# A change to a kernel

A Trainium2 kernel in raw Bass. Each change is traced through the code before it is run; then its result is given, and at the end why.

## The inputs

The reference program's inputs, by name, type and shape:

~~~text
x: float32 [4, 512, 256]
ctx_768: float32 [4, 1601, 192]
L0_attn_Wq: float32 [256, 256]
L0_attn_Wk: float32 [256, 256]
L0_attn_Wv: float32 [256, 256]
L0_attn_Wo: float32 [256, 256]
L0_attn_gamma: float32 [16]
L0_attn_beta: float32 [16]
L0_xattn_Wq: float32 [256, 512]
L0_xattn_Wk: float32 [192, 512]
L0_xattn_Wv: float32 [192, 512]
L0_xattn_Wo: float32 [512, 256]
L0_xattn_bo: float32 [256]
L0_ffn_gate_w: float32 [8, 256]
L0_ffn_w1: float32 [8, 512, 256]
L0_ffn_w2: float32 [8, 256, 512]
L0_ffn_w3: float32 [8, 512, 256]
~~~

## The kernel

This version passes the check below. Parts that the changes do not touch are left out, as marked.

~~~python
import concourse.bass as bass
from concourse import mybir
from contextlib import ExitStack
B, T, D = 4, 512, 256
P = 128
NT = T // P
KC = D // P
SH, SF = 16, 16
L, C = 1601, 192
XH, XD = 8, 64
INNER = XH * XD
E, FF = 8, 512
# ... lines 13 to 16 left out
PAIRS = XH // 2
NL = (L + P - 1) // P
LROWS = [min(P, L - P * j) for j in range(NL)]
TOP = 2
RW = D + 2
SLOTS_E = B * T
NBLK = TOP * B * T // P + E - 1
NBT = NBLK + 1
BW = 402
BSTART = [0, 400, 800, L - BW]
BEDGE = [0, 402, 802, 1202, L]
NB = len(BSTART)
def decoder_layer(nc, x, xt, ctxt, wqkv, wo_s, gamma, beta, wq, wk, wv, wo_x, bo, gate, w1, w3, w2, out):
# ... lines 30 to 34 left out
    ctx = ExitStack()
    with ctx:
        def sem(name):
            return ctx.enter_context(nc.semaphore(name))
        def keep(name, shape, dt=f32):
            return ctx.enter_context(nc.sbuf_tensor(name, shape, dt))
        def stage_buffers(stack):
            return lambda name, shape, dt=f32: stack.enter_context(nc.sbuf_tensor(name, shape, dt))
# ... lines 43 to 52 left out
        PS = ctx.enter_context(nc.psum_tensor("PS", [P, 8, 512], f32))
        both = ExitStack()
        sx = stage_buffers(both)
        WQh, WQl = sx("WQh", [P, KC, INNER], f32r), sx("WQl", [P, KC, INNER], f32r)
        WKh, WKl = sx("WKh", [P, 2, INNER], f32r), sx("WKl", [P, 2, INNER], f32r)
        WVh, WVl = sx("WVh", [P, 2, INNER], f32r), sx("WVl", [P, 2, INNER], f32r)
        WOh, WOl = sx("WOh", [P, PAIRS, D], f32r), sx("WOl", [P, PAIRS, D], f32r)
        st = ExitStack()
        ss = stage_buffers(st)
        raw = ss("raw", [P, 4, 1024])
        WSh, WSl = ss("WSh", [P, KC, 4 * D], f32r), ss("WSl", [P, KC, 4 * D], f32r)
        xt_raw = ss("xt_raw", [P, KC, T])
        xt_h, xt_l = ss("xt_h", [P, KC, T], f32r), ss("xt_l", [P, KC, T], f32r)
        cen = ss("cen", [P, 2, 2 * D])
        feat = ss("feat", [P, NT, 2 * D])
        Vn = ss("Vn", [P, NT, D])
        g_mean = ss("g_mean", [P, 2, 32])
        g_var = ss("g_var", [P, 2, 32])
        g_sd = ss("g_sd", [P, 2, 32])
        g_rs = ss("g_rs", [P, 2, 32])
        g_t = ss("g_t", [P, 2, 32])
        QX = ss("QX", [P, NT, SH, 4, SF], f32r)
        KX = ss("KX", [P, NT, SH, 4, SF], f32r)
        qT = ss("qT", [P, 2, 2, T], f32r)
        kT = ss("kT", [P, 2, 4, T], f32r)
        A = ss("A", [P, 8, T])
        VS = ss("VS", [P, NT, SH, 2 * SF])
        osb = ss("osb", [P, 2, T])
        den = ss("den", [P, NT * 4])
        rden = ss("rden", [P, NT * 4])
        y = ss("y", [P, NT, D])
        y_h, y_l = ss("y_h", [P, KC, T], f32r), ss("y_l", [P, KC, T], f32r)
        st.close()
        xs_ = ExitStack()
        sxx = stage_buffers(xs_)
        first = ExitStack()
        c_first = stage_buffers(first)("c_first", [P, 2, L])
# ... lines 90 to 99 stand in the diff
        Cc = sxx("Cc", [P, L], f32r)
        V = sxx("V", [P, NL, INNER])
        KH, KL = sxx("KH", [P, 2, L], f32r), sxx("KL", [P, 2, L], f32r)
        QH, QL = sxx("QH", [P, 2, T], f32r), sxx("QL", [P, 2, T], f32r)
        MR = sxx("MR", [P, 2, T], f32r)
# ... lines 105 to 118 stand in the diff
        xs_.close()
        both.close()
        fs = ExitStack()
        sf = stage_buffers(fs)
        u32, i32 = mybir.dt.uint32, mybir.dt.int32
        W13 = sf("W13", [P, E, 2, KC, FF])
        W2 = sf("W2", [P, E, FC, D])
        x2T = sf("x2T", [P, KC, B * T])
        G = sf("G", [P, KC, E])
        ones = sf("ones", [P, P])
        upper = sf("upper", [P, P])
        lower = sf("lower", [P, E, E])
        upto = sf("upto", [P, E, E])
        ramp = sf("ramp", [P, 5, P], i32)
        region = sf("region", [P, NT, E])
        fills = sf("fills", [P, E, P // E])
        place = sf("place", [P, NBT])
        number = sf("number", [P, NBT])
        S8 = sf("S8", [P, B * NT, E])
        cmp = sf("cmp", [P, NT, E, E])
        cmp2 = sf("cmp2", [P, NT, E, E])
        rank = sf("rank", [P, NT, E])
        smax = sf("smax", [P, NT])
        sh = sf("sh", [P, 2, NT, E])
        ex = sf("ex", [P, 2, NT, E])
        pick = sf("pick", [P, NT, TOP, E])
        taken = sf("taken", [P, NT, E])
        ahead_of = sf("ahead_of", [P, NT + 1, E])
        pos = sf("pos", [P, NT, E])
        pk = sf("pk", [P, NT, TOP, E])
        slot_f = sf("slot_f", [P, NT, TOP])
        slot_u = sf("slot_u", [P, TOP, B * NT], u32)
# ... lines 151 to 170 left out
        XBT = sf("XBT", [P, 2, KC, P])
# ... lines 172 to 179 left out
        Y = nc.dram_tensor("Y", (B * T * TOP, D), f32, kind="Internal").ap()
        fs.close()
        def bank(k, n=512, rows=P):
            return PS[0:rows, k, 0:n]
        def as32(ap):
            return ap.bitcast(f32)
        def hold(eng, s, value):
            eng.wait_ge(s, value)
            eng.nop(nofuse=True)
        def split3(pe, o, lh, ll, rh, rl, first, last):
            pe.matmul(o, lh, rh, start=first, stop=False)
            pe.matmul(o, lh, rl, start=False, stop=False)
            return pe.matmul(o, ll, rh, start=False, stop=last)
        ld_q, ld_w = sem("ld_q"), sem("ld_w")
        ld_w2 = sem("ld_w2")
        ld_x = sem("ld_x")
        ld_xt = sem("ld_xt")
        const_pool = sem("const_pool")
        const_dve = sem("const_dve")
        w_hi = sem("w_hi")
        w_lo = sem("w_lo")
        xt_hi, xt_lo = sem("xt_hi"), sem("xt_lo")
        qk_mm, v_mm = sem("qk_mm"), sem("v_mm")
        v_out, vs_ok = sem("v_out"), sem("vs_ok")
        cch, vch, fch = sem("cch"), sem("vch"), sem("fch")
        nch = sem("nch")
        lch = sem("lch")
        cen_ok, sq_ok, var_ok, sd_ok, fn_ok, nrm_ok, gm_ok, feat_ok = (sem(n) for n in (
            "cen_ok", "sq_ok", "var_ok", "sd_ok", "fn_ok", "nrm_ok", "gm_ok", "feat_ok"))
        hi_ok, lo_ok = sem("hi_ok"), sem("lo_ok")
        tq_mm, tk_mm, qT_ok, kT_ok = sem("tq_mm"), sem("tk_mm"), sem("qT_ok"), sem("kT_ok")
        sc_mm, sqr_ok, mask_ok, av_mm = sem("sc_mm"), sem("sqr_ok"), sem("mask_ok"), sem("av_mm")
        osb_ok, ot_mm, y_ok, yt_mm, yh_ok, yl_ok = (sem(n) for n in (
            "osb_ok", "ot_mm", "y_ok", "yt_mm", "yh_ok", "yl_ok"))
        o_mm, res_ok = sem("o_mm"), sem("res_ok")
        lnv_ok, lnr_ok, x1_ok = sem("lnv_ok"), sem("lnr_ok"), sem("x1_ok")
        ld_bo = sem("ld_bo")
        xconst = sem("xconst")
        ld_c = sem("ld_c")
        c_hi, c_lo = sem("c_hi"), sem("c_lo")
        xs_ok, xb_ok = sem("xs_ok"), sem("xb_ok")
        misc_mm, misc_hi, misc_ok = sem("misc_mm"), sem("misc_hi"), sem("misc_ok")
        mx_mm, mx_ok, hmax_ok = sem("mx_mm"), sem("mx_ok"), sem("hmax_ok")
        st_mm, exp_ok, pv_mm = sem("st_mm"), sem("exp_ok"), sem("pv_mm")
        pa_ok, o_ok = sem("pa_ok"), sem("o_ok")
        rec_ok, head_ok, oh_ok, ol_ok = sem("rec_ok"), sem("head_ok"), sem("oh_ok"), sem("ol_ok")
        xln_ch, xlnv_ok, xlnr_ok, x2_ok = sem("xln_ch"), sem("xlnv_ok"), sem("xlnr_ok"), sem("x2_ok")
        ld_z = sem("ld_z")
        ld_g, ld_y = sem("ld_g"), [sem(f"ld_y{k}") for k in range(B)]
        ld_e, w_ok = [sem(f"ld_e{k}") for k in range(2)], sem("w_ok")
        iota_ok, low_ok, tok_ok = sem("iota_ok"), sem("low_ok"), sem("tok_ok")
        ft_mm, ft_ok, gs_mm, s8_ok, rt_sh, rt_ex, route = (sem(n) for n in ("ft_mm", "ft_ok", "gs_mm", "s8_ok", "rt_sh", "rt_ex", "route"))
        taken_ok, rk_mm, ct_mm, slot_ok, sc_ok, tab_ok = (sem(n) for n in (
            "taken_ok", "rk_mm", "ct_mm", "slot_ok", "sc_ok", "tab_ok"))
        xb_in = [sem(f"xb_in{k}") for k in range(3)]
        y_sc = [sem(f"y_sc{k}") for k in range(3)]
        xt_mm, xc_ok, h1_mm, h3_mm, silu_ok, hm_ok = (sem(n) for n in (
            "xt_mm", "xc_ok", "h1_mm", "h3_mm", "silu_ok", "hm_ok"))
        hT_mm, hc_ok, dn_mm, ys_ok, goal_ch, goal_ok = (sem(n) for n in (
            "hT_mm", "hc_ok", "dn_mm", "ys_ok", "goal_ch", "goal_ok"))
        acc_ok = sem("acc_ok")
        fln_ch, flnv_ok, flnr_ok, x3_ok, st_out = (sem(n) for n in ("fln_ch", "flnv_ok", "flnr_ok", "x3_ok", "st_out"))
        def filled_times(j):
            return 16 * (j // 3 + 1)
        U = NL * PAIRS
# ... lines 245 to 291 stand in the diff
        PROLOGUE = [("xcopy",), ("ctx", 0), ("xt", 0), ("xt", 1), ("ctx", 1), ("ctx", 2), ("q", 0), ("ctx", 3)]
        for k in range(NB):
            PROLOGUE += [("k", 0, k)] + ([("max", 0, v) for v in range(NT * k - NT, NT * k)] if k >= 1 else [])
        PROLOGUE += [("max", 0, v) for v in range(NMX - NT, NMX)] + [("v", 0), ("mrow", 0)]
        EPILOGUE = [("ocopy", PAIRS - 1), ("total", PAIRS - 1)] + [("hout", PAIRS - 1, q) for q in range(HQ)] \
            + [("omul", PAIRS - 1), ("osplit", PAIRS - 1), ("wo", PAIRS - 1, 0), ("wo", PAIRS - 1, 1), ("stats",), ("rsqrt",), ("norm",)]
        ORDER = [(0, s) for s in PROLOGUE]
        for bb in range(B):
            ORDER += [(bb + d, s) for p in range(PAIRS) for j in range(NL) for d, s in beside(p, j, bb == 0, bb < B - 1)]
        ORDER += [(B - 1, s) for s in EPILOGUE]
        MISC = {bs: n for n, bs in enumerate(bs for bs in ORDER if bs[1][0] in ("xt", "q", "k", "v", "mrow", "total", "wo"))}
        HIGH = {bs: n for n, bs in enumerate(bs for bs in MISC if bs[1][0] in ("xt", "q", "k"))}
        NM, NH = (table[(2, ("q", 0))] - table[(1, ("q", 0))] for table in (MISC, HIGH))
        def misc(b, s):
            return MISC[(b, s)] if isinstance(b, int) else NM * b + (MISC[(1, s)] - NM)
        def highs(b, s):
            return HIGH[(b, s)] if isinstance(b, int) else NH * b + (HIGH[(1, s)] - NH)
        def before(b, p):
            return (b, p - 1) if p >= 1 else (b - 1, PAIRS - 1)
        def added(b, p, t):
            return ADDS * (PAIRS * b + p) + max(t, 1)
# ... lines 313 to 319 stand in the diff
            return BUFFER[2 * (v % 2)]
        USES = [(0, s, max_buffer(0, 0, s[2])) for s in PROLOGUE if s[0] == "max"] + [(0, ("scores", 0), score_buffer(0))]
        for bb in range(B):
            for u in range(U):
                if u + 1 < U or bb < B - 1:
                    USES.append((bb + (u + 1) // U, ("scores", (u + 1) % U), score_buffer((u + 1) % U)))
                USES += [(bb + d, s, max_buffer(bb + d, s[1], s[2])) for d, s in maxima(u // NL, u % NL, bb < B - 1)]
        LAST = {}
        for n, (bb, use, at) in enumerate(USES):
            earlier = [(eb, eu) for eb, eu, ea in USES[:n] if ea == at]
            LAST[(bb, use)] = earlier[-1] if earlier else None
        def buffer_read(eng, b, use):
            if isinstance(b, int):
                last = LAST[(b, use)]
            else:
                last = LAST[(2, use)]
                last = (b + last[0] - 2, last[1])
            if last is None:
                return
            lb, lu = last
            if lu[0] == "scores":
                eng.wait_ge(exp_ok, U * lb + lu[1] + 1)
            else:
                eng.wait_ge(mx_ok, NMX * (PAIRS * lb + lu[1]) + lu[2] + 1)
        SLOTS = QUADS * NT
        def alongside(n, first, more):
            rest = {0: [("back", 3), ("quad", 3)], 1: [("yt", 0)], 2: [("yt", 1)], 3: [("out", 0)],
                    4: [("out", 1)], 5: [("stats",)], 6: [("rsqrt",)], 7: [("norm",)]}
            own = {0: [("vs", 3)]}
            for g in range(QUADS - 1):
                if g >= 1:
                    own.setdefault(NT * g - 1, []).extend([("turn q", g + 1, 0), ("turn k", g + 1, 0)])
                own.setdefault(NT * g, []).extend([("turn q", g + 1, 1), ("turn k", g + 1, 1)])
# ... lines 353 to 360 left out
            return ([(-1, s) for s in rest.get(n, []) if not first] + [(0, s) for s in own.get(n, [])]
                    + ([(1, s) for s in ahead.get(n, [])] if more else [(0, s) for s in last.get(n, [])]))
        LATE = ("turn q", "turn k", "back", "quad", "yt", "out")
        def others_first(steps):
            return [ds for ds in steps if ds[1][0] not in LATE] + [ds for ds in steps if ds[1][0] in LATE]
        FEATURES = ("project qk", "project v", "centre", "variance", "normalise", "affine")
        OPENING = [("x",)] + [(kind, 0) for kind in FEATURES[0:3]]
        for i in range(NT):
            OPENING += [(kind, i + 1) for kind in FEATURES[0:3] if i + 1 < NT] + [(kind, i) for kind in FEATURES[3:]] \
                + ([("split", i - 1)] if i >= 1 else [])
        OPENING += [("split", NT - 1)] + [("vs", g) for g in range(3)] \
            + [("turn " + part, g, q) for g, q in ((0, 0), (0, 1), (1, 0)) for part in "qk"]
        CLOSING = [("back", 3), ("quad", 3), ("yt", 0), ("yt", 1), ("out", 0), ("out", 1), ("stats",), ("rsqrt",), ("norm",)]
        def started(b, n, least):
            return n >= least or not (isinstance(b, int) and b == 0)
        block = ctx.enter_context(nc.Block())
        @block.sync
        def _(sp):
            sp.dma_start(raw[:, 0:2, 0:3 * D], wqkv.rearrange("(c p) n -> p c n", p=P)).then_inc(ld_q, 16)
            sp.dma_start(gam[:, :], gamma.partition_broadcast(P)).then_inc(ld_w, 16)
            sp.dma_start(bet[:, :], beta.partition_broadcast(P)).then_inc(ld_w, 16)
            sp.dma_start(raw[:, 0:2, 3 * D:4 * D], wo_s.rearrange("(c p) n -> p c n", p=P)).then_inc(ld_w, 16)
            sp.dma_start(X[:, :, 0:D], x.rearrange("b (i p) d -> p (b i) d", p=P)).then_inc(ld_x, 16)
            sp.dma_start(raw[:, 2, :].rearrange("p (c n) -> p c n", c=KC),
                         wq.rearrange("(c p) n -> p c n", p=P)).then_inc(ld_w2, 16)
            sp.dma_start(raw[:, 3, :].rearrange("p (c n) -> p c n", c=PAIRS),
                         wo_x.rearrange("(c p) n -> p c n", p=P)).then_inc(ld_w2, 16)
            sp.dma_start(bo_t[:, :], bo.partition_broadcast(P)).then_inc(ld_bo, 16)
            sp.wait_ge(w_lo, 2)
            for k, w in ((0, wk), (1, wv)):
                sp.dma_start(raw[:, k, 0:INNER], w[0:P, :]).then_inc(ld_w2, 16)
                for half in range(2):
                    sp.dma_start(raw[64 * half:64 * half + 64, k, INNER:], w[P:C, :]).then_inc(ld_w2, 16)
            with sp.Fori(1, B) as b:
                hold(sp, xt_lo, b)
# ... lines 396 to 402 stand in the diff
                sp.dma_start(raw_context(b, k)[:, 0, :], cb[0:P, cols]).then_inc(ld_c, 16)
                for half in range(2):
                    sp.dma_start(raw_context(b, k)[64 * half:64 * half + 64, 1, :], cb[P:C, cols]).then_inc(ld_c, 16)
            sp.wait_ge(w_lo, 6)
            for k in range(NB):
                context_in(0, k)
            with sp.Fori(1, B) as b:
                for k in range(NB):
                    context_in(b, k)
            sp.wait_ge(x2_ok, NT * B + 1)
            sp.dma_start(G[:, :, :], gate.rearrange("(c p) e -> p c e", p=P)).then_inc(ld_g, 16)
            def load_expert(e):
                for m, w in enumerate((w1, w3)):
                    sp.dma_start(W13[:, e, m, :, :], w[e].rearrange("(c p) n -> p c n", p=P)).then_inc(ld_e[e % 2], 16)
                sp.dma_start(W2[:, e, :, :], w2[e].rearrange("(c p) n -> p c n", p=P)).then_inc(ld_e[e % 2], 16)
            load_expert(0)
            for e in range(E):
                if e + 1 < E:
                    load_expert(e + 1)
                sp.wait_ge(ld_e[e % 2], 48 * (e // 2 + 1))
                sp.nop(nofuse=True).then_inc(w_ok, 1)
            for k in range(3):
                sp.wait_ge(y_sc[k], 16 * len(range(k, NBLK, 3)))
            for tb in range(B):
                rows = slice(TOP * T * tb, TOP * T * (tb + 1))
                sp.dma_start(yl[:, tb, :, :], Y[rows, :].rearrange("(i p k) d -> p i (k d)", p=P, k=TOP)).then_inc(ld_y[tb], 16)
            for tb in range(B):
                sp.wait_ge(x3_ok, NT * (tb + 1))
                sp.dma_start(out[tb].rearrange("(i p) d -> p i d", p=P), X[:, NT * tb:NT * tb + NT, 0:D]).then_inc(st_out, 16)
            sp.wait_ge(st_out, 16 * B)
        N_LDW = 3
        @block.gpsimd
        def _(pool):
            pool.memset(ident[:, :], 0.0).then_inc(const_pool, 1)
            pool.memset(neg_half[:, :], -0.5).then_inc(const_pool, 1)
            pool.wait_ge(const_pool, 2)
            pool.affine_select(out=ident[:, :], in_=ident[:, :], compare_op=ALU.not_equal, fill=1.0,
                               base=0, pattern=[[-1, P]], channel_multiplier=1).then_inc(const_pool, 1)
            pool.wait_ge(ld_w, 16 * N_LDW)
            def step(b, s):
                if s[0] == "rsqrt":
                    pool.wait_ge(lnv_ok, b + 1)
                    pool.tensor_tensor(ln_rs[:, :], ln_ve[:, :], neg_half[:, 0:NT], ALU.pow).then_inc(lnr_ok, 1)
            def attention(b, first, more):
                for n in range(SLOTS):
                    for j in range(4):
                        u, c = 4 * n + j, n % NT
                        hold(pool, sqr_ok, 64 * b + u + 1)
# ... lines 451 to 453 left out
                    for d, s in alongside(n, first, more):
# ... lines 455 to 475 left out
            def step(b, s):
                if s[0] == "rsqrt":
                    pool.wait_ge(xlnv_ok, b + 1)
                    pool.tensor_tensor(ln_rs[:, :], ln_ve[:, :], neg_half[:, 0:NT], ALU.pow).then_inc(xlnr_ok, 1)
                if s[0] == "xcopy":
# ... lines 481 to 483 left out
                if s[0] == "omul":
                    p = s[1]
                    pool.wait_ge(rec_ok, HQ * (PAIRS * b + p + 1))
                    pool.wait_ge(o_ok, PAIRS * b + p + 1)
                    if started(b, p, 1):
                        pool.wait_ge(ol_ok, PAIRS * b + p)
                    pool.tensor_tensor(O[:, :], O_raw[:, :], R[:, :], ALU.mult).then_inc(head_ok, 1)
                if s[0] == "osplit":
                    p = s[1]
                    pool.wait_ge(oh_ok, PAIRS * b + p + 1)
                    pool.tensor_tensor(O_l, O[:, :], as32(O_h), ALU.subtract).then_inc(ol_ok, 1)
            def add(b, p, t):
                r, sums = LROWS[t], acc[:, p % 2, :, :]
                pool.wait_ge(exp_ok, U * b + NL * p + t + 1)
                if t == 1:
                    if started(b, p, 2):
                        pb, pp = before(*before(b, p))
                        pool.wait_ge(misc_mm, misc(pb, ("total", pp)) + 1)
                    ins = pool.tensor_tensor(sums, PX[:, (NL * p) % NP, :, :], PX[:, (NL * p + 1) % NP, :, :], ALU.add)
                else:
                    pool.wait_ge(pa_ok, added(b, p, t - 1))
                    ins = pool.tensor_tensor(sums[0:r], sums[0:r], PX[0:r, (NL * p + t) % NP, :, :], ALU.add)
                ins.then_inc(pa_ok, 1)
            def cross_attention(b, first, more):
                for p in range(PAIRS):
                    for j in range(NL):
                        if j >= 1:
                            add(b, p, j)
                        for d, s in beside(p, j, first, more):
# ... lines 513 to 556 left out
            for j in range(NBLK):
                pool.wait_ge(goal_ok, j + 1)
                pool.wait_ge(ys_ok, j + 1)
                pool.indirect_dma_start(Y[:, :], bass.IndirectOffsetOnAxis(ap=goal_u[:, j:j + 1], axis=0), yb[:, j % 3, :], None,
                                        bounds_check=B * T * TOP - 1, oob_is_err=False).then_inc(y_sc[j % 3], 16)
# ... lines 562 to 565 left out
        def _(act):
            act.dma_start(xt_raw[:, :, :], xt[0].rearrange("(c p) t -> p c t", p=P)).then_inc(ld_xt, 16)
# ... lines 568 to 603 left out
            def step(b, s):
# ... lines 605 to 617 left out
                if kind == "yt":
                    act.wait_ge(yt_mm, KC * b + i + 1)
# ... lines 620 to 622 left out
            def squared_scores(b, n):
                for j in range(4):
                    u, c = 4 * n + j, n % NT
                    act.wait_ge(sc_mm, 64 * b + u + 1)
                    if started(b, u, 8):
                        act.wait_ge(av_mm, 16 * b + (u - 8) // 4 + 1)
                    act.activation(A[:, u % 8, P * c:T], PS[:, 4 + u % 2, P * c:T], ACT.Square,
                                   scale=0.25).then_inc(sqr_ok, 1)
            def attention(b, first, more):
                for n in range(SLOTS):
                    if n + 1 < SLOTS:
                        squared_scores(b, n + 1)
                    elif more:
                        squared_scores(b + 1, 0)
                    for d, s in others_first(alongside(n, first, more)):
                        step(b + d, s)
            for s in OPENING:
                step(0, s)
                if s == ("x",):
                    act.wait_ge(ld_w, 16 * N_LDW)
                    act.copy(WSh[:, :, 3 * D:], raw[:, 0:2, 3 * D:]).then_inc(w_hi, 1)
            flat = XG.rearrange("r c -> (r c)")
            given = x.rearrange("b t d -> (b t d)")
            for k in range(E):
                act.dma_start(flat[B * T * D * k:B * T * D * (k + 1)].rearrange("(p f) -> p f", p=P),
                              given.rearrange("(p f) -> p f", p=P)).then_inc(ld_z, 16)
            left = E * SLOTS_E * RW - E * B * T * D
            act.dma_start(flat[E * B * T * D:].rearrange("(p f) -> p f", p=P),
                          given[0:left].rearrange("(p f) -> p f", p=P)).then_inc(ld_z, 16)
            squared_scores(0, 0)
            attention(0, True, True)
            with act.Fori(1, B - 1) as b:
                attention(b, False, True)
            attention(B - 1, False, False)
            for s in CLOSING:
                step(B - 1, s)
            def context_high(b, k):
                n, lo, hi = BEDGE[k + 1] - BEDGE[k], BEDGE[k], BEDGE[k + 1]
                act.wait_ge(ld_c, 48 * NB * b + 48 * (k + 1) if started(b, 0, 1) else 48 * NB)
                if started(b, k, 1):
                    act.wait_ge(c_lo, 8 * b + 2 * k)
                if k == 0 and started(b, 0, 1):
                    act.wait_ge(misc_mm, misc(b - 1, ("k", PAIRS - 1, NB - 1)) + 1)
                act.copy(Ch[:, lo:hi], raw_context(b, k)[:, 0, :]).then_inc(c_hi, 1)
                act.copy(Cc[0:64, lo:hi], raw_context(b, k)[0:64, 1, :]).then_inc(c_hi, 1)
                act.copy(c_tmp[64:P, 0:n], raw_context(b, k)[64:P, 1, :]).then_inc(c_hi, 1)
            def step(b, s):
                kind = s[0]
                if kind == "ctx":
# ... lines 672 to 678 stand in the diff
                    act.wait_ge(pv_mm, U * b + NL * (p + 1))
                    if started(b, p, 1):
                        act.wait_ge(head_ok, PAIRS * b + p)
                    act.copy(O_raw[:, :], bank(4)).then_inc(o_ok, 1)
                if kind == "osplit":
                    p = s[1]
                    act.wait_ge(head_ok, PAIRS * b + p + 1)
                    if started(b, p, 1):
                        pb, pp = before(b, p)
                        act.wait_ge(misc_mm, misc(pb, ("wo", pp, 1)) + 1)
                    act.copy(O_h, O[:, :]).then_inc(oh_ok, 1)
                if kind not in ("xt", "q", "k", "v", "mrow", "total"):
                    return
                act.wait_ge(misc_mm, misc(b, s) + 1)
                if kind == "xt":
                    act.copy(x1_h[:, s[1], :], bank(7)).then_inc(misc_hi, 1)
                if kind == "q":
                    act.copy(QH[:, s[1] % 2, :], bank(7)).then_inc(misc_hi, 1)
                if kind == "k":
                    lo, hi = BEDGE[s[2]], BEDGE[s[2] + 1]
                    act.copy(KH[:, s[1] % 2, lo:hi], PS[:, 7, lo - BSTART[s[2]]:hi - BSTART[s[2]]]).then_inc(misc_hi, 1)
                if kind == "v":
                    r = LROWS[s[1]]
                    act.copy(V[0:r, s[1], :], bank(7, rows=r)).then_inc(misc_ok, 1)
                if kind == "mrow":
                    act.activation(MR[:, s[1] % 2, :], bank(7), ACT.Copy, scale=-1.0).then_inc(misc_ok, 1)
                if kind == "total":
                    if started(b, s[1], 1):
                        act.wait_ge(rec_ok, HQ * (PAIRS * b + s[1]))
                    act.copy(total[:, :], bank(7)).then_inc(misc_ok, 1)
            def exponent(b, u):
                p, j = u // NL, u % NL
                act.wait_ge(st_mm, U * b + u + 1)
                if started(b, u, NP):
                    act.wait_ge(pv_mm, U * b + u - NP + 1)
                    ob, ou = (b, u - NP) if u >= NP else (b - 1, u - NP + U)
                    act.wait_ge(pa_ok, added(ob, ou // NL, ou % NL))
# ... lines 716 to 718 left out
            def cross_attention(b, first, more):
                for p in range(PAIRS):
                    for j in range(NL):
                        u = NL * p + j
                        for d, s in early(p, j, first, more):
                            if s[0] == "ocopy":
# ... lines 725 to 727 left out
                        elif more:
                            exponent(b + 1, 0)
                        for d, s in beside(p, j, first, more):
                            if s[0] != "ocopy":
# ... lines 732 to 742 left out
            def tokens_out(n):
                act.wait_ge(ft_mm, n + 1)
                act.copy(x2T[:, n % KC, T * (n // KC):T * (n // KC + 1)], bank(n % 2)).then_inc(ft_ok, 1)
            act.wait_ge(x2_ok, NT * B + 1)
            for b in range(B):
                for c in range(KC):
                    tokens_out(KC * b + c)
# ... lines 750 to 754 left out
            def block_in(j):
# ... lines 756 to 758 left out
                first = act.value_load(table[0:1, 1, j:j + 1], min_val=0, max_val=E * SLOTS_E - P)
                act.dma_start(XB[:, j % 3, :], XG[bass.ds(first, P), :]).then_inc(xb_in[j % 3], 16)
            def block_turned(j):
# ... lines 762 to 764 left out
                act.copy(XBT[:, j % 2, :, :], bank(4, KC * P).rearrange("p (c t) -> p c t", c=KC))\
# ... lines 766 to 791 left out
        def _(dve):
# ... lines 793 to 872 left out
            def layer_statistics(b):
                for i in range(NT):
                    xi = X[:, bass.ds(NT * b + i, 1), 0:D].rearrange("p o d -> p (o d)")
                    hold(dve, res_ok, 2 * b + i // 2 + 1)
# ... lines 877 to 889 left out
            def step(b, s):
# ... lines 891 to 907 left out
                if kind == "yt":
                    dve.wait_ge(yh_ok, KC * b + i + 1)
# ... lines 910 to 914 left out
                if kind == "stats":
                    layer_statistics(b)
                if kind == "norm":
# ... lines 918 to 920 left out
            def attention(b, first, more):
                for n in range(SLOTS):
                    steps = alongside(n, first, more)
                    if n % NT == NT - 1:
                        quad_out(b, n // NT)
                    for d, s in steps:
                        if s[0] not in LATE and s[0] != "x":
                            step(b + d, s)
                    for d, s in steps:
                        if s[0] in LATE and s[0] != "x":
                            step(b + d, s)
                    if (1, ("x",)) in steps:
# ... lines 933 to 947 left out
            def context_low(b, k):
                n, lo, hi = BEDGE[k + 1] - BEDGE[k], BEDGE[k], BEDGE[k + 1]
                dve.wait_ge(c_hi, 12 * b + 3 * k + 1)
                dve.tensor_tensor(Cl[:, lo:hi], raw_context(b, k)[:, 0, :], as32(Ch[:, lo:hi]), ALU.subtract)\
                    .then_inc(c_lo, 1)
                dve.wait_ge(c_hi, 12 * b + 3 * k + 3)
                dve.tensor_tensor(Cc[64:P, lo:hi], raw_context(b, k)[64:P, 1, :], as32(c_tmp[64:P, 0:n]), ALU.subtract)\
                    .then_inc(c_lo, 1)
            def layer_statistics(b):
                for i in range(NT):
                    xi = X[:, bass.ds(NT * b + i, 1), 0:D].rearrange("p o d -> p (o d)")
                    hold(dve, misc_ok, misc(b, ("wo", PAIRS - 1, i // 2)) + 1)
                    ins = dve.bn_stats(ln_st[:, i, :], xi)
                ins.then_inc(xln_ch, 1)
                hold(dve, xln_ch, 2 * b + 1)
# ... lines 963 to 973 left out
            def head_out(b, p, q):
                t = slice(T // HQ * q, T // HQ * (q + 1))
                if q == 0:
                    dve.wait_ge(misc_ok, misc(b, ("total", p)) + 1)
                    if started(b, p, 1):
                        dve.wait_ge(head_ok, PAIRS * b + p)
                dve.reciprocal(R[:, t], total[:, t]).then_inc(rec_ok, 1)
            def step(b, s):
                kind = s[0]
                if kind == "ctx":
                    context_low(b, s[1])
                if kind == "stats":
                    layer_statistics(b)
                if kind == "norm":
                    layer_norm(b)
                if kind == "hout":
                    head_out(b, s[1], s[2])
                if kind == "max":
                    p, v = s[1], s[2]
                    n = NMX * (PAIRS * b + p) + v
                    k = max_buffer(b, p, v)
                    dve.wait_ge(mx_mm, n + 1)
                    if started(b, p, 2) and v == 0:
                        dve.wait_ge(hmax_ok, PAIRS * b + p - 1)
                    dve.tensor_reduce(mxp[:, p % 2, :, v % NT, v // NT:v // NT + 1].rearrange("p a o -> p (a o)"), PS[:, k:k + 2, 0:BW], AX, ALU.max)\
                        .then_inc(mx_ok, 1)
                    if v == NMX - 1:
                        dve.wait_ge(mx_ok, n + 1)
                        if started(b, p, 2):
                            pb, pp = before(*before(b, p))
                            dve.wait_ge(misc_mm, misc(pb, ("mrow", pp)) + 1)
                        dve.tensor_reduce(mx[:, p % 2, :, 0:P:XD].rearrange("p i a -> p a i"), mxp[:, p % 2, :, :, :], AX, ALU.max).then_inc(hmax_ok, 1)
                if kind in ("xt", "q", "k"):
                    dve.wait_ge(misc_hi, highs(b, s) + 1)
                if kind == "xt":
# ... lines 1009 to 1011 left out
                if kind == "k":
                    lo, hi = BEDGE[s[2]], BEDGE[s[2] + 1]
                    dve.tensor_tensor(KL[:, s[1] % 2, lo:hi], PS[:, 7, lo - BSTART[s[2]]:hi - BSTART[s[2]]],
                                      as32(KH[:, s[1] % 2, lo:hi]), ALU.subtract).then_inc(misc_ok, 1)
                if kind == "wo":
                    xi = X[:, bass.ds(NT * b + 2 * s[2], 2), 0:D]
                    dve.wait_ge(misc_mm, misc(b, s) + 1)
                    if s[1] >= 1:
                        dve.wait_ge(misc_ok, misc(b, ("wo", s[1] - 1, s[2])) + 1)
# ... lines 1021 to 1023 left out
            def cross_attention(b, first, more):
                for p in range(PAIRS):
                    for j in range(NL):
                        for d, s in maxima(p, j, more) + beside(p, j, first, more):
# ... lines 1028 to 1121 left out
            rt(dve.tensor_scalar(void[:, :], void[:, :], 2.0 * B * T * TOP, None, ALU.mult))
# ... lines 1123 to 1178 left out
        def _(pe):
# ... lines 1180 to 1182 left out
            def project_qk(t, i):
# ... lines 1184 to 1187 left out
                for c in range(KC):
                    mm = split3(pe, bank(2), xt_h[:, c, rows], xt_l[:, c, rows], WSh[:, c, 0:2 * D], WSl[:, c, 0:2 * D],
                                c == 0, c == KC - 1)
                mm.then_inc(qk_mm, 1)
            def project_v(t, i):
# ... lines 1193 to 1195 left out
                for c in range(KC):
                    mm = split3(pe, bank(3, D), xt_h[:, c, rows], xt_l[:, c, rows], WSh[:, c, 2 * D:3 * D],
                                WSl[:, c, 2 * D:3 * D], c == 0, c == KC - 1)
# ... lines 1199 to 1209 left out
            def score(b, n, j):
# ... lines 1211 to 1216 left out
                pe.matmul(PS[:, 4 + u % 2, P * c:T], kT[:, g % 2, j, P * c:P * c + P],
                          qT[:, g % 2, j // 2, P * c:T], start=True, stop=True).then_inc(sc_mm, 1)
            def value(b, n, j):
# ... lines 1220 to 1225 left out
                mm = pe.matmul(PS[32 * j:32 * j + 32, 6, P * c:T], VS[:, c, 4 * g + j, :], A[:, u % 8, P * c:T],
# ... lines 1227 to 1238 left out
            def step(b, s):
# ... lines 1240 to 1250 left out
                if kind == "yt":
                    pe.wait_ge(y_ok, QUADS * b + QUADS)
                    if i >= 1:
                        pe.wait_ge(yl_ok, KC * b + i)
# ... lines 1255 to 1257 left out
                if kind == "out":
                    pe.wait_ge(yl_ok, KC * b + KC)
                    if i >= 1:
                        pe.wait_ge(res_ok, 2 * b + i)
                    for half in range(2):
                        t = slice(P * (2 * i + half), P * (2 * i + half) + P)
                        for c in range(KC):
                            mm = split3(pe, PS[:, 7, D * half:D * half + D], y_h[:, c, t], y_l[:, c, t],
                                        WSh[:, c, 3 * D:], WSl[:, c, 3 * D:], c == 0, c == KC - 1)
                    mm.then_inc(o_mm, 1)
            PE_STEPS = ("project qk", "project v", "turn q", "turn k", "back", "yt", "out")
            def attention(b, first, more):
                for n in range(SLOTS):
                    steps = [(d, s) for d, s in alongside(n, first, more) if s[0] in PE_STEPS]
                    half = (len(steps) + 1) // 2
                    for j in range(4):
                        if n + 1 < SLOTS:
                            score(b, n + 1, j)
                        elif more:
                            score(b + 1, 0, j)
                        if j == 1:
                            for d, s in steps[:half]:
# ... lines 1280 to 1282 left out
                    for d, s in steps[half:]:
# ... lines 1284 to 1302 left out
            def heads(p):
                return [(half, slice(XD * half, XD * half + XD)) for half in range(2)]
            def row_maxima(b, p, v):
                n, i, k, bk = NMX * (PAIRS * b + p) + v, v % NT, v // NT, max_buffer(b, p, v)
                if i == 0:
                    pe.wait_ge(misc_ok, misc(b, ("k", p, k)) + 1)
                buffer_read(pe, b, ("max", p, v))
                for half, rows in heads(p):
                    mm = pe.matmul(bank(bk + half, BW), QH[rows, p % 2, P * i:P * i + P],
                                   KH[rows, p % 2, BSTART[k]:BSTART[k] + BW], start=True, stop=True)
                mm.then_inc(mx_mm, 1)
            def step(b, s):
# ... lines 1315 to 1317 left out
                if kind not in ("xt", "q", "k", "v", "mrow", "total", "wo"):
                    return
                if not (isinstance(b, int) and misc(b, s) == 0):
                    pe.wait_ge(misc_ok, misc(b, s))
                bk = bank(7)
                if kind == "xt":
                    pe.wait_ge(xs_ok, b + 1)
                    for i in range(NT):
                        mm = pe.transpose(bk[:, P * i:P * i + P], xs[:, i, P * s[1]:P * s[1] + P], ident[:, :])
                if kind == "q":
                    w = slice(P * s[1], P * s[1] + P)
                    for c in range(KC):
                        mm = split3(pe, bk, WQh[:, c, w], WQl[:, c, w], x1_h[:, c, :], x1_l[:, c, :],
                                    c == 0, c == KC - 1)
                if kind == "k":
                    pe.wait_ge(c_lo, 8 * b + 2 * s[2] + 2)
                    w = slice(P * s[1], P * s[1] + P)
                    cols = slice(BSTART[s[2]], BSTART[s[2]] + BW)
                    mm = context_product(bk[:, 0:BW], lambda wc: (WKh if wc[1] == "h" else WKl)[:, wc[0], w],
                                         lambda cc: cc[:, cols], True)
                if kind == "v":
                    r = LROWS[s[1]]
                    cols = slice(P * s[1], P * s[1] + r)
                    mm = context_product(bk[0:r, :], lambda cc: cc[:, cols],
                                         lambda wc: (WVh if wc[1] == "h" else WVl)[:, wc[0], :], False)
                if kind == "mrow":
                    pe.wait_ge(hmax_ok, PAIRS * b + s[1] + 1)
                    for i in range(NT):
                        mm = pe.matmul(PS[:, 7, P * i:P * i + P], mx[:, s[1] % 2, i, :], unit[:, :], start=True, stop=True)
                if kind == "total":
                    pe.wait_ge(pa_ok, added(b, s[1], NL - 1))
                    for half, rows in heads(s[1]):
                        mm = pe.matmul(PS[rows, 7, :], sum64[:, :], acc[:, s[1] % 2, half, :], start=True, stop=True)
                if kind == "wo":
                    pe.wait_ge(ol_ok, PAIRS * b + s[1] + 1)
                    for half in range(2):
                        t = slice(P * (2 * s[2] + half), P * (2 * s[2] + half) + P)
                        mm = split3(pe, bk[:, D * half:D * half + D], OHL[:, 0, t], OHL[:, 1, t], WOh[:, s[1], :], WOl[:, s[1], :],
                                    True, True)
                mm.then_inc(misc_mm, 1)
            def scores_t(b, u):
                p, j = u // NL, u % NL
                if j == 0:
                    pe.wait_ge(misc_ok, misc(b, ("mrow", p)) + 1)
                buffer_read(pe, b, ("scores", u))
                keys, r = slice(P * j, P * j + LROWS[j]), LROWS[j]
                for n, (k_, q_) in enumerate(((KH, QH), (KH, QL), (KL, QH), (one_row, MR))):
                    for half, rows in heads(p):
                        lhs = one_row[rows, 0:r] if k_ is one_row else k_[rows, p % 2, keys]
                        mm = pe.matmul(bank(score_buffer(u) + half, rows=r), lhs, q_[rows, p % 2, :], start=(n == 0), stop=(n == 3))
                mm.then_inc(st_mm, 1)
            def values_t(b, u):
                p, j = u // NL, u % NL
                if p == 0:
                    pe.wait_ge(misc_ok, misc(b, ("v", j)) + 1)
                pe.wait_ge(exp_ok, U * b + u + 1)
                if j == 0 and started(b, p, 1):
                    pe.wait_ge(o_ok, PAIRS * b + p)
                for half, rows in heads(p):
                    mm = pe.matmul(PS[rows, 4, :], V[0:LROWS[j], j, P * p + XD * half:P * p + XD * half + XD],
                                   PX[0:LROWS[j], u % NP, half, :], start=(j == 0), stop=(j == NL - 1))
# ... lines 1379 to 1381 left out
            def cross_attention(b, first, more):
                for p in range(PAIRS):
                    for j in range(NL):
                        u = NL * p + j
                        if u + 1 < U:
                            scores_t(b, u + 1)
                        elif more:
                            scores_t(b + 1, 0)
                        for d, s in maxima(p, j, more) + early(p, j, first, more):
# ... lines 1391 to 1393 left out
                        elif not first:
                            values_t(b - 1, U - 1)
                        for d, s in late(p, j, first, more):
# ... lines 1397 to 1408 left out
            def tokens_turn(b):
                for c in range(KC):
                    n = KC * b + c
# ... lines 1412 to 1416 left out
            def gate_scores(b):
                pe.wait_ge(ft_ok, KC * b + KC)
                if b >= 2:
                    pe.wait_ge(s8_ok, b - 1)
                for i in range(NT):
                    t = NT * b + i
                    for c in range(KC):
                        mm = pe.matmul(PS[:, 2 + b % 2, E * i:E * i + E], x2T[:, c, P * t:P * t + P], G[:, c, :], start=(c == 0),
                                       stop=(c == KC - 1))
# ... lines 1426 to 1447 left out
            def block_turn(j):
# ... lines 1449 to 1451 left out
                for c in range(KC):
                    mm = pe.transpose(PS[:, 4, P * c:P * c + P], XB[:, j % 3, P * c:P * c + P], ident[:, :])
                mm.then_inc(xt_mm, 1)
            def up(j, m, e):
# ... lines 1456 to 1460 left out
                for c in range(KC):
                    mm = pe.matmul(bank(2 * m + j % 2), XBT[:, j % 2, c, :], W13[:, bass.ds(e, 1), m, c, :].rearrange("p o n -> p (o n)"),
                                   start=(c == 0), stop=(c == KC - 1))
# ... lines 1464 to 1495 left out
def kernel(**inputs):
# ... lines 1497 to 1501 left out
    lay = {
        "x": a["x"],
        "xt": a["x"].transpose(0, 2, 1),
        "ctxt": a["ctx_768"].transpose(0, 2, 1),
        "wqkv": _np.concatenate([a["L0_attn_Wq"], a["L0_attn_Wk"], a["L0_attn_Wv"]]).T,
        "wo_s": a["L0_attn_Wo"].T,
# ... lines 1508 to 1514 left out
        "gate": a["L0_ffn_gate_w"].T,
# ... lines 1516 to 1525 left out
    o = nc.dram_tensor("out_0", (B, T, D), _mybir.dt.float32, kind="ExternalOutput").ap()
# ... lines 1527 to 1529 left out
~~~

## The check

Each version is built for the chip and then run in the instruction-level simulator with its race detector on. The run must end, and the outputs must be finite and agree with the reference within bounds. A version can fail by a data race, a semaphore race, a deadlock, NaN or inf, wrong values, a read of memory that it has not written, or a refusal by the build. The simulator fills memory that was never written with NaN and refuses most reads of bytes that still belong to an earlier tile. The race detector takes semaphore waits and drains, with what follows from them, as order. Queue order serves between TensorE's matmuls and transposes, except in the row-tile case below; on another engine it does not order a compute instruction's write after an earlier compute instruction's read, whatever the distance. It also counts as data races, when nothing orders them, two engines on one PSUM bank and 32-partition quadrant, reads included; two matmuls from different row tiles of one tiling mode into one bank and quadrant; and two Pool instructions in which different Q7 cores both read or both write the same 16 partitions, the cores being counted from each operand's start partition. A wait on an engine's compute instruction covers its earlier compute instructions. Most reads of SBUF or PSUM bytes last written under another tensor's name are refused, padding included.

## Change 1, to the kernel above

~~~diff
--- before.py
+++ after.py
@@ -90,10 +90,10 @@
         first.close()
         NP = 4
         PX = sxx("PX", [P, NP, 2, T])
-        c_raw = sxx("c_raw", [P, 2, BW])
+        c_raw = sxx("c_raw", [P, 2, 2, BW])
         def raw_context(b, k):
             return c_first[:, :, BEDGE[k]:BEDGE[k + 1]] if isinstance(b, int) and b == 0 \
-                else c_raw[:, :, 0:BEDGE[k + 1] - BEDGE[k]]
+                else c_raw[:, k % 2, :, 0:BEDGE[k + 1] - BEDGE[k]]
         c_tmp = sxx("c_tmp", [P, BW], f32r)
         Ch = sxx("Ch", [P, L], f32r)
         Cl = sxx("Cl", [P, L], f32r)
@@ -105,14 +105,14 @@
         one_row = sxx("one_row", [P, P], f32r)
         sum64 = sxx("sum64", [P, XD])
         acc = sxx("acc", [P, 2, 2, T])
-        xs = sxx("xs", [P, NT, D])
         x1_h, x1_l = sxx("x1_h", [P, KC, T], f32r), sxx("x1_l", [P, KC, T], f32r)
         mxp = sxx("mxp", [P, 2, 2, NT, NB])
         mx = sxx("mx", [P, 2, NT, P], f32r)
         unit = sxx("unit", [P, P], f32r)
         O_raw = sxx("O_raw", [P, T])
-        total = sxx("total", [P, T])
-        R = sxx("R", [P, T])
+        TR = sxx("TR", [P, 2, T])
+        total, R = TR[:, 0, :], TR[:, 1, :]
+        xs = TR[:, :, :].rearrange("p a t -> p (a t)").rearrange("p (i d) -> p i d", d=D)
         O = sxx("O", [P, T])
         OHL = sxx("OHL", [P, 2, T], f32r)
         O_h, O_l = OHL[:, 0, :], OHL[:, 1, :]
@@ -245,47 +245,48 @@
         NMX = NT * NB
         HQ = 2
         ADDS = NL - 1
+        ALONE = (6, 9, 10)
         def early(p, j, first, more):
             steps = []
             if p >= 1 or not first:
                 ob, op = (0, p - 1) if p >= 1 else (-1, PAIRS - 1)
                 if j == 1:
-                    steps += [(ob, ("ocopy", op))]
+                    steps += [(ob, ("ocopy", op)), (ob, ("total", op)), (ob, ("hout", op, 0))]
+                if j == 3:
+                    steps += [(ob, ("omul", op))]
                 if j == 5:
-                    steps += [(ob, ("total", op))]
-                if 6 <= j < 6 + HQ:
-                    steps += [(ob, ("hout", op, j - 6))]
-                if j == 8:
-                    steps += [(ob, ("omul", op))]
-                if j == 9:
                     steps += [(ob, ("osplit", op))]
-                if j in (11, 12):
-                    steps += [(ob, ("wo", op, j - 11))]
-            if p == 1 and not first:
-                steps += {0: [(-1, ("stats",))], 1: [(-1, ("rsqrt",))], 4: [(-1, ("norm",))]}.get(j, [])
+                if j in (7, 8):
+                    steps += [(ob, ("wo", op, j - 7))]
             if p + 1 < PAIRS or more:
                 nb, q = (p + 1) // PAIRS, (p + 1) % PAIRS
                 if j == 0:
                     steps += [(nb, ("q", q))]
-                if 1 <= j <= NB:
-                    steps += [(nb, ("k", q, j - 1))]
-                if j == 10:
+                if 2 <= j < 2 + NB:
+                    steps += [(nb, ("k", q, j - 2))]
+                if j == 11:
                     steps += [(nb, ("mrow", q))]
+            if (p >= 1 or not first) and j == 2:
+                steps += [(ob, ("hout", op, 1))]
+            if p == 0 and not first:
+                steps += {9: [(-1, ("stats",))], 10: [(-1, ("rsqrt",))], 11: [(-1, ("norm",))]}.get(j, [])
             if p == PAIRS - 2 and more:
-                steps += {4: [(1, ("xcopy",))], 6: [(1, ("xt", 0))], 7: [(1, ("xt", 1))]}.get(j, [])
-                if j in (5, 7, 9, 11):
-                    steps += [(1, ("ctx", (j - 5) // 2))]
+                steps += {6: [(1, ("xcopy",))], 9: [(1, ("xt", 0))], 10: [(1, ("xt", 1))], 11: [(1, ("ctx", 0))], 12: [(1, ("ctx", 1))]}.get(j, [])
+            if p == PAIRS - 1 and more:
+                steps += {0: [(1, ("ctx", 2))], 1: [(1, ("ctx", 3))]}.get(j, [])
+            if p == 0 and j in ALONE:
+                steps += [(0, ("v", j + 1))]
             return steps
         def late(p, j, first, more):
             steps = []
-            if p == 0 and j + 1 < NL:
+            if p == 0 and j + 1 < NL and j not in ALONE:
                 steps += [(0, ("v", j + 1))]
             if p == PAIRS - 1 and j == NL - 1 and more:
                 steps += [(1, ("v", 0))]
             return steps
         def maxima(p, j, more):
-            if (p + 1 < PAIRS or more) and 2 <= j < 2 + NMX // 2:
-                return [((p + 1) // PAIRS, ("max", (p + 1) % PAIRS, v)) for v in (2 * j - 4, 2 * j - 3)]
+            if (p + 1 < PAIRS or more) and 3 <= j < 3 + NMX // 2:
+                return [((p + 1) // PAIRS, ("max", (p + 1) % PAIRS, v)) for v in (2 * j - 6, 2 * j - 5)]
             return []
         def beside(p, j, first, more):
             return early(p, j, first, more) + late(p, j, first, more)
@@ -313,7 +314,7 @@
         BUFFER = (0, 2, 5)
         def score_buffer(u):
             issued = (u - 1) % NL
-            return BUFFER[1] if 2 <= issued <= 9 or issued in (0, 11) else BUFFER[0]
+            return BUFFER[1] if 3 <= issued <= 10 or issued in (1, 12) else BUFFER[0]
         def max_buffer(b, p, v):
             if isinstance(b, int) and b == 0 and p == 0:
                 return BUFFER[(v + 1) % 3]
@@ -396,7 +397,7 @@
                 sp.dma_start(xt_raw[:, :, :], xt[bass.ds(b, 1)].rearrange("o (c p) t -> p (o c) t", p=P)).then_inc(ld_xt, 16)
             def context_in(b, k):
                 if not (isinstance(b, int) and b == 0):
-                    hold(sp, c_lo, 8 * b + 2 * k)
+                    hold(sp, c_lo, 8 * b + 2 * k - 2)
                 n = BEDGE[k + 1] - BEDGE[k]
                 cols = slice(BEDGE[k], BEDGE[k + 1])
                 cb = ctxt[bass.ds(b, 1)].rearrange("o c l -> (o c) l")
@@ -672,7 +673,7 @@
                     context_high(b, s[1])
                 if kind == "xcopy":
                     if started(b, 0, 1):
-                        act.wait_ge(misc_mm, misc(b - 1, ("xt", KC - 1)) + 1)
+                        act.wait_ge(head_ok, PAIRS * (b - 1) + PAIRS - 2)
                     act.copy(xs[:, :, :], X[:, bass.ds(NT * b, NT), 0:D]).then_inc(xs_ok, 1)
                 if kind == "ocopy":
                     p = s[1]
~~~

### Trace

1. The diff, in order.
 - `c_raw` becomes `[P, 2, 2, BW]`, and `raw_context` picks slot `k % 2`.
 - `xs` loses its own tensor. `TR` `[P, 2, T]` holds `total` and `R`, and `xs` is a view of both.
 - `early`, `late` and `maxima` are rescheduled, with `ALONE` added (bank 7, banks 0-1, 2-3, 5-6; `misc_*`, `mx_*`, `rec_ok`, `head_ok`).
 - `score_buffer` gets new slots.
 - `context_in` holds on `c_lo` at `8 * b + 2 * k - 2`, which is 2 lower.
 - `xcopy` on ScalarE swaps its `misc_mm` wait for one on `head_ok`.

2. Space and overlays. `c_raw` grows from 3216 to 6432 bytes and `xs` gives back 4096, so the stack shrinks by about 880. `PX` takes 16384 bytes, exactly the bytes of `raw`, and covers all 12808 of `c_first`, so `c_raw` starts beyond `c_first`. It lies in `WSh` (offsets 16384 to 24576). The DMA for (1,0) needs `c_lo` 6, an increment of the cross phase on VectorE. That follows the last norm, hence the last "out" matmul that read `WSh`. `TR` runs from 132384 to 136480, inside `A` but for its last 32 bytes, which lie in `VS`. ScalarE has passed `act.wait_ge(yt_mm, KC * b + i + 1)` of the closing by then, which covers the value matmuls that read `A` and `VS`. No conflict in space is found.

3. Does the slot wait in `context_in` protect the bytes? For k >= 2 the slot's last user is (b,k-2), whose second `c_lo` makes 8b+2(k-2)+2 = 8b+2k-2. For k < 2 it is (b-1,k+2), giving 8(b-1)+2(k+2)+2 = 8b+2k-2. VectorE waits `12 * b + 3 * k + 3` on `c_hi` before its second subtraction, so ScalarE's three reads are covered too. Overwriting is excluded.

4. Does `xs` over `total` and `R` collide? `xcopy` of batch b stands at p=2, j=6 of batch b-1 and waits `head_ok` for 4(b-1)+2, the omul of head pair 1 (Pool, j=3). That omul follows both reciprocals through `rec_ok`, so `total` and `R` have been read. The next writer of `total` is the copy for pair 2, at p=3, j=1. It waits `misc_mm` of that total, which PE issues after the xt transposes at j=9 and 10. Pool's own xcopy lines are left out. If they read `xs`, the total matmul's wait on `pa_ok` (pair 2's add 12, later on Pool) covers them. The old wait on xt of the previous batch is implied, since `head_ok` follows a later total.

5. Do the tables still count right? The prologue has 9 numbered steps. Batch 0 lacks three (total and two wo of pair 3), and in later batches these sit at p=0, j=1, 7, 8. Steps from p >= 1 therefore differ by NM from batch to batch, the last batch's later steps apart. The symbolic uses reaching batch 0 are mrow 3, total 2 and 3, and wo 2 and 3, all at p >= 1 or in the next batch, so the numbers agree.

6. Can the new order of steps deadlock? At p, j=1, PE issues scores first, then total, which needs Pool's add 12 of the previous pair; that needs only an exponent whose scores went out earlier. ScalarE's ocopy needs value 12, issued at j=0. hout 0 and 1 (j=1, 2) precede omul (3), osplit (5) and wo (7, 8). k0 to k3 at j=2 to 5 precede maxima v0 (j=3), v4 (5), v8 (7) and v12 (9). hmax comes at j=10 and mrow at j=11. ctx 2 and 3 at p=3, j=0 and 1 precede k0 at j=2. `ob` is bound where j == 2 uses it. No cycle appears.

7. PSUM buffers: scores issued at j=0,1,2,3 use banks 0, 2, 0, 2; at 10, 11, 12 they use 2, 0, 2. Maxima at j=3 to 10 alternate between 0 and 5. `USES` is built from the same functions in PE's order, scores then maxima, and `buffer_read` waits for the last reader. The reuse is ordered.

8. Who else depends on one context load at a time? Every load ends in `.then_inc(ld_c, 16)`, three DMAs per chunk, 48 in all. The consumer waits `48 * NB * b + 48 * (k + 1) if started(b, 0, 1) else 48 * NB`. For batch 0 all four chunks are in flight and the wait is for 192, the full sum, which is sound. In the earlier version, context_in(1,1) held for `c_lo` 10, so chunk (1,0) was consumed before another increment could reach `ld_c`.

9. Now by hand. (1,0) is issued at `c_lo` >= 8+0-2 = 6, and (1,1) at `c_lo` >= 8+2-2 = 8, the end of batch 0's ctx 3. Neither bound says anything about (1,0) having landed. (1,2) needs 10, after ctx (1,0). So when ScalarE waits `ld_c` >= 192+48 = 240 for (1,0), six DMAs of 16 may be counting towards 288. For example, 40 increments from (1,0) and 8 from (1,1) make 240 with part of (1,0) still missing.

10. Does another line order them? On sync, `context_in` has only the `hold` on `c_lo` before its three starts, with no wait on `ld_c`. Both go through the SP queue, yet the Trainium skill's DMA page says completion is not FIFO per issuing engine. It also warns that two DMAs in flight sharing one semaphore can satisfy a wait for the first before it has landed, and asks for one semaphore per in-flight slot. The same kernel alternates `ld_e[e % 2]` and `xb_in[j % 3]` for overlapping loads. The suspicion stands.

11. Other trips: for (1,1), the wait is 288, while (1,2) may be issued once `c_lo` is 10, that is, once (1,0) is consumed, and it too can add to `ld_c` before (1,1) lands. For (2,0), the wait is 432, with (2,0) issued at 14 and (2,1) at 16. The middle batch behaves like the first. Only (3,3), the last chunk, has nothing behind it.

12. Weighing: slot reuse, the `TR` alias, the numbering and the bank plan all close on printed waits. The shared `ld_c` does not: from batch 1 on, its waits can be met by increments of the next chunk. A reader passing early would also read bytes still being written, but the root is the semaphore wait that different increments can meet. The forecast is a semaphore race on `ld_c`, first at ctx (1,0), with a data race on `c_raw` as the less likely report.

Verdict before the run: it fails with a semaphore race (chance of passing: 7 in 100).

### Result

The version failed with a semaphore race.

~~~text
SemaphoreRace: Activation (I-3364) waits for semaphore $151 ld_c >= 240, which can be met by SP (I-109) (incremented it to 208), SP (I-114) (incremented it to 224), SP (I-115) (incremented it to 240) and also by SP (I-122) (incremented it to 256), SP (I-127) (incremented it to 272), SP (I-128) (incremented it to 288): on hardware the wait may pass after either.
~~~

## Trying a fix

Step 9 found this: `ld_c >= 240` is the wait of ctx (1,0); the increments to 208, 224 and 240 are chunk (1,0), and those to 288 are chunk (1,1). Each `c_raw` slot needs its own semaphore and count, which keeps both loads in flight and cures step 11's trips too.

~~~diff
--- before.py
+++ after.py
@@ -216,5 +216,5 @@
         ld_bo = sem("ld_bo")
         xconst = sem("xconst")
-        ld_c = sem("ld_c")
+        ld_c = [sem(f"ld_c{k}") for k in range(2)]
         c_hi, c_lo = sem("c_hi"), sem("c_lo")
         xs_ok, xb_ok = sem("xs_ok"), sem("xb_ok")
@@ -402,7 +402,7 @@
                 cols = slice(BEDGE[k], BEDGE[k + 1])
                 cb = ctxt[bass.ds(b, 1)].rearrange("o c l -> (o c) l")
-                sp.dma_start(raw_context(b, k)[:, 0, :], cb[0:P, cols]).then_inc(ld_c, 16)
+                sp.dma_start(raw_context(b, k)[:, 0, :], cb[0:P, cols]).then_inc(ld_c[k % 2], 16)
                 for half in range(2):
-                    sp.dma_start(raw_context(b, k)[64 * half:64 * half + 64, 1, :], cb[P:C, cols]).then_inc(ld_c, 16)
+                    sp.dma_start(raw_context(b, k)[64 * half:64 * half + 64, 1, :], cb[P:C, cols]).then_inc(ld_c[k % 2], 16)
             sp.wait_ge(w_lo, 6)
             for k in range(NB):
@@ -660,5 +660,5 @@
             def context_high(b, k):
                 n, lo, hi = BEDGE[k + 1] - BEDGE[k], BEDGE[k], BEDGE[k + 1]
-                act.wait_ge(ld_c, 48 * NB * b + 48 * (k + 1) if started(b, 0, 1) else 48 * NB)
+                act.wait_ge(ld_c[k % 2], 24 * NB * b + 48 * (k // 2 + 1) if started(b, 0, 1) else 24 * NB)
                 if started(b, k, 1):
                     act.wait_ge(c_lo, 8 * b + 2 * k)
~~~

Batch 0 puts two chunks on each semaphore and waits for all 96. Chunk (1,0) then completes `ld_c[0]` at 144; (1,2), next on it, is issued at `c_lo` 10, after ctx (1,0) passed its wait. (1,0) itself follows ctx (0,2), and (1,1) follows ctx (0,3). One more semaphore should fit. The remaining risk is a fault in the new schedule or the `TR` overlay, or a left-out use of `ld_c`. Chance of passing: 86 in 100.

The patched version passed the check.

The pass confirms that splitting `ld_c` by chunk parity removes the reported race and that no second fault showed in the simulator; the patched version was not run on a chip. The patch cures the fault. It gives up nothing of the change: two chunks may still be in flight, and no hold is raised. The load, its counts and its wait were tested only together. The printed lines show no other place to mend.

## Why change 1 failed

The deciding rule is on the Trainium skill's DMA page: one semaphore per in-flight slot, since increments of two loads in flight can fill the same wait. Before the change, the hold at `8 * b + 2 * k` protected these lines. The three DMAs of one chunk may share a semaphore, because the wait is for their full sum. That page reports stale data measured on trn2 from this pattern, so a chip could be harmed too, though the run does not show how often a load here would still be landing at its wait.

The trace in hindsight. The forecast was right. Steps 9 and 10 decided it and hold: the starts at `c_lo` 6 and 8 say nothing of a landing, and nothing on sync orders the two chunks. The message repeats the wait and the six DMAs; the `c_lo` bounds come from the code alone. The patched version, with only `ld_c` altered, agrees in the simulator with the space, alias, numbering and bank plan of steps 2 to 7. The possible data race on `c_raw` in step 12 shares this root, and none is reported for the patched version. Step 4 leaves Pool's xcopy lines open, and step 6 takes the value issue at j=0 partly from left-out lines.

To carry over. When a change lets two loads be in flight at once, check that no increment of one can help to meet a wait meant for the other. One semaphore per in-flight slot does this if each slot's next load is ordered after the wait on its previous load, or after the increments which that wait counts. Loads may share a semaphore where the wait is for their full sum, as batch 0's do, and later increments are ordered in the same way.
